# A change to a kernel

A Trainium2 kernel in raw Bass. Each change is traced through the code before it is run; then its result is given, and at the end why.

## The inputs

From the reference program:

~~~python
kernel_name = 'mk_vit_tower_postln_d1_tok_img768_r4_138674'
~~~

The reference program's inputs, by name, type and shape:

~~~text
x: float32 [8, 3, 512, 192]
L0_tok_freq_bands: float32 [6]
L0_tok_W: float32 [192, 6912]
L0_attn_w_qkv: float32 [576, 192]
L0_attn_b_qkv: float32 [576]
L0_attn_w_proj: float32 [192, 192]
L0_attn_b_proj: float32 [192]
L0_ffn_gate_w: float32 [8, 192]
L0_ffn_w13: float32 [8, 1024, 192]
L0_ffn_w2: float32 [8, 192, 512]
L0_ffn_norm_w: float32 [8, 192]
~~~

## The kernel

This version passes the check below. Parts that the changes do not touch are left out, as marked.

~~~python
from contextlib import ExitStack
import concourse.bass as bass
from concourse import mybir
F32 = mybir.dt.float32
F32R = mybir.dt.float32r
U32 = mybir.dt.uint32
ALU = mybir.AluOpType
ACT = mybir.ActivationFunctionType
AX = mybir.AxisListType
P = 128
BATCHES = 8
SEQ = 512
TILES = SEQ // P
TOKENS = BATCHES * SEQ
D = 192
HALF = D // 2
VALUES = 3 * D
BANDS = 6
XCHUNKS = 5
# ... lines 20 to 26 stand in the diff
SLOTS = E * CAP
ROW = D + 1
NOWHERE = 1 << 20
ROUND = 12582912.0
TWO_PI = 6.283185
# ... lines 32 to 42 stand in the diff
def place(i, u):
    if isinstance(i, int) and i == 0:
        return (1 + u) % 2, (1 + u) // 2
    return (u + 1) % 2, UNITS // 2 * i + (1 - TAIL_UNITS + u) // 2
def first_a(i):
# ... lines 48 to 56 stand in the diff
    with ExitStack() as keep:
        sb = lambda name, shape: keep.enter_context(nc.sbuf_tensor(name, shape, F32))
# ... lines 59 to 70 stand in the diff
        sem = lambda name: ctx.enter_context(nc.semaphore(name))
        wk = sb("wk", [P, KTILES, D])
        fb = sb("fb", [P, 9])
        xt = sb("xt", [P, XCHUNKS, SEQ])
        turn = sb("turn", [P, RING_T, SEQ])
        frac = sb("frac", [P, RING_T, SEQ])
# ... lines 77 to 94 stand in the diff
        mv = sb("mv", [P, TILES, 2])
        rstd = sb("rstd", [P, TILES])
        h1 = sb("h1", [P, TILES, D])
# ... lines 98 to 101 left out
        gw = sb("gw", [HALF, 2, E])
        lg = sb("lg", [P, TILES, E])
# ... lines 104 to 107 left out
        both = sb("both", [P, TILES, E])
# ... lines 109 to 117 left out
        pair = [ps(f"pair{j}", [P, 2, 512]) for j in range(2)]
        psO = ps("psO", [P, 512])
        psM = ps("psM", [P, 512])
        loaded = sem("loaded")
# ... lines 122 to 126 left out
        preset = sem("preset")
        turn_in, frac_in = sem("turn_in"), sem("frac_in")
        sine_arg, cosine_arg = sem("sine_arg"), sem("cosine_arg")
        feat_in, feat_free = sem("feat_in"), sem("feat_free")
# ... lines 131 to 138 stand in the diff
        h1_in, h1_saved, z_free = sem("h1_in"), sem("h1_saved"), sem("z_free")
        ss_in, rz_in = sem("ss_in"), sem("rz_in")
        picks_in, z_in = sem("picks_in"), sem("z_in")
        scattered = sem("scattered")
        norm_step, tail_step = sem("norm_step"), sem("tail_step")
# ... lines 144 to 151 stand in the diff
            return pair[p]
        def has_left(eng, i, u):
            p, n = place(i, u)
            eng.wait_ge(left[p], n + 2)
        @block.sync
        def _(sp):
            per = KTILES // WPIECES
            sp.dma_start(xt[:, 0, :], x[0, :, 0, :]).then_inc(x_in[0], 16)
            for j in range(WPIECES):
                sp.dma_start(wk[:, j * per:(j + 1) * per, :], wtok[:, j * per:(j + 1) * per, :]).then_inc(wk_in[j], 16)
# ... lines 162 to 168 stand in the diff
            rows = buf.rearrange("(p s) d -> p (s d)", p=P)
            n = 20 * ROW
            for j in range(SLOTS // P // 20):
                sp.dma_start(rows[:, j * n:(j + 1) * n],
                             pr[:, :, :, :].rearrange("p a b s -> p (a b s)")[:, 0:n]).then_inc(filled, 16)
            rows = ybuf.rearrange("(p s) d -> p (s d)", p=P)
            n = QUADS * SEQ
            for j in range(8):
                sp.dma_start(rows[:, j * n:(j + 1) * n],
                             osb[:, :, :].rearrange("p q s -> p (q s)")).then_inc(filled, 16)
            def load_x(bt):
                for c in range(XCHUNKS):
                    last = min(6 * (c + 1), ANGLES)
                    sp.wait_ge(turn_in, (bt - 1) * ANGLES + last)
                    sp.wait_ge(frac_in, (bt - 1) * ANGLES + last)
                    sp.dma_start(xt[:, c, :], x[bass.ds(bt, 1), :, c, :].rearrange("a p s -> (a p) s")).then_inc(x_in[c], 16)
            def save_h1(j):
                sp.wait_ge(h1_in, j + 1)
                sp.dma_start(h1d[bass.ds(j, 1)].rearrange("a p n -> (a p) n"),
                             h1[:, :, :].rearrange("p t d -> p (t d)")).then_inc(h1_saved, 16)
# ... lines 189 to 194 left out
            sp.wait_ge(h1_saved, (BATCHES + 1) * 16)
        @block.vector
        def _(dve):
            def band(a):
                return (a // BANDS, a % BANDS) if a < 4 * BANDS else (4, BANDS + a - 4 * BANDS)
            def turns(bt, a):
# ... lines 201 to 205 left out
                nc.vector.tensor_scalar(turn[:, a % RING_T, :], xt[:, c, :], fb[:, f:f + 1], ROUND,
                                        ALU.mult, ALU.add).then_inc(turn_in, 1)
            def angle(bt, a):
                if a == 0:
                    turns(bt, 0)
                s = a % RING_T
                dve.wait_ge(turn_in, bt * ANGLES + a + 1)
                dve.wait_ge(frac_in, bt * ANGLES + a + 1)
                nc.vector.scalar_tensor_tensor(out=frac[:, s, :], in0=turn[:, s, :], scalar=ROUND,
                                               in1=frac[:, s, :], op0=ALU.subtract,
                                               op1=ALU.subtract).then_inc(sine_arg, 1)
                if a + 1 < ANGLES:
                    turns(bt, a + 1)
# ... lines 219 to 227 stand in the diff
                nc.vector.stream_shuffle(den[:, :], osb[:, q, :], [16 + m % 16 for m in range(32)]).then_inc(norm_step, 1)
# ... lines 229 to 235 stand in the diff
                steps = [0]
                def step(ins):
                    steps[0] += 1
# ... lines 239 to 241 left out
                p = filled_up(dve, i, u0)
                dve.wait_ge(hres_in, j + 1)
                nc.vector.tensor_tensor(r[:, :, :], p[:, :, :].rearrange("p b (t n) -> p (b t) n", n=256)[:, :, 0:D],
                                        hres[:, :, :], ALU.add).then_inc(left[place(i, u0)[0]], 1)
# ... lines 246 to 249 left out
                dve.sem_inc(alone, 1)
# ... lines 251 to 253 left out
                for a in T_ANGLES[0]:
                    ahead(a)
                dve.wait_ge(rstd_in, j + 1)
                dve.wait_ge(h1_saved, j * 16 + 16)
                for t in range(TILES):
# ... lines 259 to 265 stand in the diff
                dve.wait_ge(z_free, j + 1)
                for t in range(TILES):
                    nc.vector.tensor_scalar(z[:, t, :, 0:D], h1[:, t, :].unsqueeze(1).to_broadcast([P, TOPK, D]),
                                            rz[:, t:t + 1], 2.0, ALU.mult, ALU.mult)
                step(nc.vector.tensor_scalar(z[:, :, :, D].bitcast(U32),
                                             dst[:, :].rearrange("p (t k) -> p t k", k=TOPK), 0.0, None, ALU.add))
                after_step()
                step(nc.vector.tensor_scalar(dst[:, :], dst[:, :], float(SEQ * TOPK), None, ALU.add))
                p = filled_up(dve, i, u0 + 2)
                nc.vector.tensor_copy(lg[:, :, :], p[:, 0, 0:TILES * E].rearrange("p (t e) -> p t e", e=E)
                                      ).then_inc(left[place(i, u0 + 2)[0]], 1)
                has_left(dve, i, u0 + 2)
                dve.sem_inc(alone, 1)
# ... lines 279 to 281 left out
                dve.sem_inc(alone, 1)
# ... lines 283 to 299 left out
                dve.sem_inc(picks_in, 1)
# ... lines 301 to 303 left out
                nc.vector.tensor_copy(posx[:, :, :], p[:, 0, 0:TILES * E].rearrange("p (t e) -> p t e", e=E)
                                      ).then_inc(left[place(i, u0 + 3)[0]], 1)
# ... lines 306 to 317 left out
                step(nc.vector.tensor_tensor(sidx_f[:, :], pos[:, :], base[:, :], ALU.add))
                after_step()
                step(nc.vector.tensor_tensor(sidx[:, :], sidx_f[:, :], far[:, :], ALU.add))
                after_step()
                dve.sem_inc(z_in, 1)
                for a in T_ANGLES[3]:
                    ahead(a)
                assert steps[0] == TAIL_STEPS, steps[0]
            def attention(i, bt, has_tail=True):
# ... lines 327 to 357 stand in the diff
                    w = first_a(i) + u
                    p = filled_up(dve, i, w)
                    nc.vector.tensor_reduce(mx[:, t:t + 2, hd], p[:, :, :], AX.X, ALU.max
                                            ).then_inc(left[place(i, w)[0]], 1)
# ... lines 362 to 368 stand in the diff
            nc.vector.memset(osb[:, :, :], 0.0).then_inc(fills, 1)
            dve.wait_ge(fills, 2)
            nc.vector.memset(pr[:, :, :, :].rearrange("p a b s -> p (a b s)")[:, 0:20 * ROW]
# ... lines 372 to 403 stand in the diff
            attention(BATCHES - 1, None)
            normalise(BATCHES - 1, QUADS - 1)
            tail(BATCHES - 1, BATCHES - 1, UNITS - 1, None)
        @block.scalar
        def _(act):
            def product(bt, a):
# ... lines 410 to 414 left out
                nc.scalar.activation(frac[:, a % RING_T, :], xt[:, c, :], ACT.Copy,
                                     scale=fb[:, f:f + 1]).then_inc(frac_in, 1)
            def features(bt, a):
                s = a % RING_T
                act.wait_ge(sine_arg, bt * ANGLES + a + 1)
                act.wait_ge(feat_free, bt * KTILES + 2 * a + 1)
                nc.scalar.activation(feat[:, 2 * a % RING_F, :], frac[:, s, :], ACT.Sin,
                                     scale=-TWO_PI).then_inc(feat_in, 1)
                act.wait_ge(cosine_arg, bt * ANGLES + a + 1)
                act.wait_ge(feat_free, bt * KTILES + 2 * a + 2)
                nc.scalar.activation(feat[:, (2 * a + 1) % RING_F, :], turn[:, s, :], ACT.Sin,
                                     bias=cst[:, C_HPI:C_HPI + 1], scale=-TWO_PI).then_inc(feat_in, 1)
                if a + RING_T < ANGLES:
                    product(bt, a + RING_T)
            def embedding_leaves(bt):
# ... lines 430 to 434 left out
                nc.scalar.activation(h[:, :, :], tokacc[:, :, 0:D], ACT.Copy).then_inc(h_in, 1)
            def tail(j, bt):
                ahead = lambda a: bt is not None and a + 2 < ANGLES and features(bt, a + 2)
                for a in T_ANGLES[0]:
                    ahead(a)
                act.wait_ge(h1_in, j + 1)
                act.wait_ge(z_free, j + 1)
                for t in range(TILES):
                    last = nc.scalar.activation(z[:, t, 0, 0:D], h1[:, t, :], ACT.Square, accum_out=ss[:, t:t + 1])
                last.then_inc(ss_in, 1)
                for gap in T_ANGLES[1:]:
                    for a in gap:
# ... lines 447 to 476 stand in the diff
                        ahead(a)
# ... lines 478 to 484 stand in the diff
                    nc.scalar.activation(osb[:, q, :], psO[:, :], ACT.Copy).then_inc(osb_in, 1)
                ub = first_b(i, bt is not None)
                for n in range(NPV):
                    act.wait_ge(pr_free, i * NPV + n + 1)
                    for j in range(2):
                        u = ub + 2 * n + j
                        p = filled_up(act, i, u)
                        nc.scalar.activation(pr[:, n % 2, 2 * j:2 * j + 2, :], p[:, :, :], ACT.Exp,
                                             scale=HD ** -0.5).then_inc(left[place(i, u)[0]], 1)
                    if n % TILES == 0 and n > 0:
                        leave(n // TILES - 1)
                leave(QUADS - 1)
            act.dma_start(fb[:, :], fband).then_inc(fband_in, 16)
            act.dma_start(cst[:, :], consts).then_inc(const_in, 16)
            act.wait_ge(fband_in, 16)
            for a in range(RING_T):
                product(0, a)
# ... lines 502 to 510 stand in the diff
            attention(BATCHES - 1, None)
            tail(BATCHES - 1, None)
        @block.tensor
        def _(pe):
# ... lines 515 to 526 left out
            def pair_free(i, u):
                p, n = place(i, u)
                pe.wait_ge(left[p], n + 1)
                return pair[p]
            def transposes(src, p):
# ... lines 532 to 535 left out
                last.then_inc(full, 1)
            def tail(j, i, u0, bt):
                angle = lambda a: bt is not None and embed(bt, a)
                pe.wait_ge(onorm_in, j * QUADS + QUADS)
                p = pair_free(i, u0)
# ... lines 541 to 547 stand in the diff
                    angle(a)
                pe.wait_ge(h1_in, j + 1)
                transposes(h1, pair_free(i, u0 + 1))
                for a in T_ANGLES[1]:
                    angle(a)
                has_left(pe, i, u0 + 1)
# ... lines 554 to 560 stand in the diff
                    angle(a)
                pe.wait_ge(picks_in, j + 1)
                p = pair_free(i, u0 + 3)
                nc.tensor.matmul(p[:, 0, 0:TILES * E], cst[:, C_UP:C_UP + P],
                                 both[:, :, :].rearrange("p t e -> p (t e)"), start=True, stop=False)
                nc.tensor.matmul(p[:, 0, 0:TILES * E], cst[:, C_ONE:C_ONE + P],
                                 run[:, 0:TILES, :].rearrange("p t e -> p (t e)"), start=False, stop=True).then_inc(full, 1)
                for a in T_ANGLES[3]:
# ... lines 569 to 602 stand in the diff
                        angle(a)
                has_left(pe, i, first_a(i) + A_UNITS - 1)
                for t in range(TILES):
                    last = nc.tensor.matmul(psM[HALF:P, t * P:(t + 1) * P], mx[:, t, :], ident, start=True, stop=True)
                last.then_inc(mrow_full, 1)
                if bt is not None:
                    pe.wait_ge(h_in, bt + 1)
                    transposes(h, pair_free(i, first_a(i) + A_UNITS))
                pe.wait_ge(mrow_in, i + 1)
                ub = first_b(i, bt is not None)
                def weigh(n):
                    q, t = n // TILES, n % TILES
                    has_left(pe, i, ub + 2 * n)
                    has_left(pe, i, ub + 2 * n + 1)
                    if t == 0 and not (isinstance(i, int) and i * QUADS + q == 0):
                        pe.wait_ge(osb_in, i * QUADS + q)
                    for j in range(4):
                        last = nc.tensor.matmul(psO[32 * j:32 * j + 32, :], v[:, t, 4 * q + j, :], pr[:, n % 2, j, :],
                                                start=(t == 0), stop=(t == TILES - 1))
# ... lines 622 to 634 stand in the diff
                weigh(NPV - 1)
            pe.sem_inc(feat_free, RING_F)
# ... lines 637 to 645 stand in the diff
            attention(0, 1, has_tail=False)
            with pe.Fori(1, BATCHES - 1) as i:
                has_left(pe, i - 1, UNITS - B_UNITS - 1)
                attention(i, i + 1)
            has_left(pe, BATCHES - 2, UNITS - B_UNITS - 1)
# ... lines 651 to 653 left out
        def _(pool):
            nhalf = cst[:, C_NHALF:C_NHALF + TILES]
            def keep_h(i):
                pool.wait_ge(h_in, i + 1)
                pool.sem_inc(alone, 1)
                nc.gpsimd.tensor_copy(hres[:, :, :], h[:, :, :]).then_inc(hres_in, 1)
            def tail(j):
                pool.wait_ge(var_in, j + 1)
                pool.sem_inc(alone, 1)
                nc.gpsimd.tensor_scalar(rstd[:, :], mv[:, :, 1], 1e-5, None, ALU.add).then_inc(pool_step, 1)
# ... lines 664 to 666 left out
                pool.sem_inc(alone, 1)
                nc.gpsimd.tensor_scalar(rz[:, :], ss[:, :], 4.0 / D, 1e-6, ALU.mult, ALU.add).then_inc(pool_step, 1)
                pool.wait_ge(pool_step, j * POOL_STEPS + 2)
                nc.gpsimd.tensor_tensor(rz[:, :], rz[:, :], nhalf, ALU.pow).then_inc(rz_in, 1)
            def scatter(j):
                pool.wait_ge(z_in, j + 1)
                pool.sem_inc(alone, 1)
# ... lines 674 to 681 left out
                pool.sem_inc(z_free, 1)
            pool.sem_inc(z_free, 1)
# ... lines 684 to 692 left out
def experts(nc, nw, w13, w2, buf, ybuf, h1d, cst, h1_all, cw, gap_all, kept_all):
    NG, GS = 5, 2 * P
    CH = HID // P
    PG = 2 * NG
    NT = BATCHES * TILES
    with ExitStack() as ctx:
        sb = lambda name, shape, dt=F32: ctx.enter_context(nc.sbuf_tensor(name, shape, dt))
        ps = lambda name, shape: ctx.enter_context(nc.psum_tensor(name, shape, F32))
        sem = lambda name: ctx.enter_context(nc.semaphore(name))
# ... lines 702 to 742 left out
        def _(sp):
            def weights(ep, p):
                if not (isinstance(ep, int) and ep == 0):
                    sp.wait_ge(wl_in, 3 * (2 * ep + p) - 3)
                sp.dma_start(w13r[p][:, :, :], w13[bass.ds(2 * ep + p, 1)].rearrange("a p k n -> (a p) k n")).then_inc(w_in[p], 16)
                sp.dma_start(w2r[p][:, :, :], w2[bass.ds(2 * ep + p, 1)].rearrange("a p k n -> (a p) k n")).then_inc(w_in[p], 16)
            def rows(ep, m):
                if m >= NG or not (isinstance(ep, int) and ep == 0):
                    sp.wait_ge(y_out[(m + 1) % 2], 32 * (NG * ep + (m - NG) // 2 + 1))
# ... lines 752 to 754 left out
            def pair(ep, first=False):
                for m in range(PG):
# ... lines 757 to 759 left out
                    if first and m == 4:
                        sp.dma_start(h1_all[:, :, :].rearrange("p (i t) d -> p i (t d)", t=TILES),
                                     h1d.rearrange("i p n -> p i n")).then_inc(h1_got, 16)
            sp.dma_start(nws[:, :, :], nw).then_inc(nw_in, 16)
# ... lines 764 to 769 left out
        def _(pe):
# ... lines 771 to 778 left out
            def hidden(ep, m):
# ... lines 780 to 783 left out
                for c in range(CH):
                    pe.wait_ge(g_free, (ep * PG + m) * CH + c + 1)
                    for j in range(2):
                        cols = slice(j * HID + c * P, j * HID + (c + 1) * P)
                        terms = [(w, zz, k) for w, zz in ((w13h, zh), (w13l, zh), (w13h, zl)) for k in range(2)]
# ... lines 789 to 792 left out
            def output(ep, m):
# ... lines 794 to 796 left out
                for s in range(2):
                    terms = [(a, w, c) for c in range(CH) for a, w in ((ah, w2h), (ah, w2l), (al, w2h))]
# ... lines 799 to 802 left out
            def pair(ep, more, first=False):
# ... lines 804 to 823 left out
        def _(act):
            def split(ep, p, x):
                raw, hi, _, scale = pieces(p, (nwp, nwq)[p])[x]
# ... lines 827 to 831 left out
                nc.scalar.activation(hi, raw, ACT.Copy, scale=scale).then_inc(wh_in, 1)
            def group(ep, m):
# ... lines 834 to 836 left out
                nc.scalar.activation(zh[m % 2][:, :, :], psT[m % 2][0:HALF, :, :], ACT.Copy).then_inc(zh_in, 1)
            def high(ep, m, c):
# ... lines 839 to 841 left out
                nc.scalar.activation(ah[m % 2][:, c, :], av[:, c, :], ACT.Copy).then_inc(ah_in, 1)
            def leave(ep, m):
# ... lines 844 to 846 left out
                nc.scalar.activation(ysb[m % 2][:, :, :], psY[m % 2][:, :, 0:D], ACT.Copy).then_inc(y_in, 1)
            def pair(ep, more, first=False):
# ... lines 849 to 867 left out
            act.sem_inc(y_in, 2)
            nc.scalar.activation(second[:, :], gap_all[:, :], ACT.Exp).then_inc(exp_in, 1)
# ... lines 870 to 878 left out
        def _(dve):
# ... lines 880 to 885 left out
            def split(ep, p, x):
                if x == 0:
                    scale_of(ep, p)
                raw, hi, lo, scale = pieces(p, (nwp, nwq)[p])[x]
                dve.wait_ge(wh_in, (2 * ep + p) * 3 + x + 1)
                nc.vector.scalar_tensor_tensor(out=lo, in0=raw, scalar=scale, in1=hi.bitcast(F32), op0=ALU.mult,
                                               op1=ALU.subtract).then_inc(wl_in, 1)
            def group(ep, m):
                dve.wait_ge(zh_in, ep * PG + m + 1)
                nc.vector.tensor_tensor(zl[m % 2][:, :, :], psT[m % 2][0:HALF, :, :], zh[m % 2][:, :, :].bitcast(F32),
                                        ALU.subtract).then_inc(zl_in, 1)
            def low(ep, m, c):
                dve.wait_ge(ah_in, (ep * PG + m) * CH + c + 1)
                nc.vector.tensor_tensor(al[m % 2][:, c, :], av[:, c, :], ah[m % 2][:, c, :].bitcast(F32),
                                        ALU.subtract).then_inc(al_in, 1)
            def pair(ep, more):
                for m in range(PG):
# ... lines 903 to 905 left out
                    for c in range(CH):
# ... lines 907 to 910 left out
                        nc.vector.tensor_tensor(av[:, c, :], sg[:, c, :], psG[c][:, 1, :], ALU.mult).then_inc(av_in, 1)
                        dve.wait_ge(av_in, n + 1)
                        dve.sem_inc(g_free, 1)
# ... lines 914 to 919 left out
            dve.sem_inc(g_free, CH)
            dve.sem_inc(al_in, 1)
            dve.sem_inc(zl_in, 2)
# ... lines 923 to 945 left out
        def _(pool):
            def write(ep, m):
                pool.wait_ge(y_in, ep * PG + m + 3)
                pool.sem_inc(scaled, 1)
# ... lines 950 to 963 left out
            for s in range(2):
                pool.wait_ge(y_out[s], 32 * NG * E // 2)
def combine(nc, ybuf, out, cst, h1_all, cw):
    with ExitStack() as ctx:
        sb = lambda name, shape, dt=F32: ctx.enter_context(nc.sbuf_tensor(name, shape, dt))
        sem = lambda name: ctx.enter_context(nc.semaphore(name))
# ... lines 970 to 983 left out
        def _(sp):
            for b in range(BATCHES):
                sp.dma_start(f[:, b, :, :, :].rearrange("p t k d -> p t (k d)"),
                             ybuf.rearrange("(b t p k) d -> b p t (k d)", t=TILES, p=P, k=TOPK)[b]).then_inc(got[b], 16)
            for b in range(BATCHES):
                sp.wait_ge(res_in, b + 1)
                sp.dma_start(out[b].rearrange("(t p) d -> p t d", p=P), res[:, b, :, :]).then_inc(written, 16)
            sp.wait_ge(written, BATCHES * 16)
        @block.vector
        def _(dve):
            def normal(b):
                dve.wait_ge(rstd_in, b + 1)
                nc.vector.scalar_tensor_tensor(out=shift[:, b, :], in0=mv[:, b, :, 0], scalar=-1.0,
                                               in1=rstd[:, b, :], op0=ALU.mult, op1=ALU.mult).then_inc(shift_in, 1)
# ... lines 998 to 1023 left out
        def _(pool):
            for b in range(BATCHES):
                pool.wait_ge(var_in, b + 1)
                nc.gpsimd.tensor_scalar(rstd[:, b, :], mv[:, b, :, 1], 1e-5, None, ALU.add).then_inc(pool_step, 1)
# ... lines 1028 to 1031 left out
        def _(act):
            for b in range(BATCHES):
                act.wait_ge(shift_in, b + 1)
                for t in range(TILES):
                    last = nc.scalar.activation(res[:, b, t, :], r[:, b, t, :], ACT.Identity,
                                                scale=rstd[:, b, t:t + 1], bias=shift[:, b, t:t + 1])
                last.then_inc(res_in, 1)
def _layout(x, L0_tok_freq_bands, L0_tok_W, L0_attn_w_qkv, L0_attn_b_qkv, L0_attn_w_proj, L0_attn_b_proj,
# ... lines 1040 to 1053 left out
    for n in range(ANGLES):
        for s in range(2):
# ... lines 1056 to 1058 left out
            else:
                m = n - 4 * BANDS
                wk[2 * n + s, :64] = w[4 * P:, s, 2 * m]
# ... lines 1062 to 1071 stand in the diff
    pw[:, :, :HD] = wp.T.reshape(QUADS, 4, HD, D)
    pw[0, 0, HD] = bp
    a["wproj"] = np.ascontiguousarray(pw.reshape(QUADS, P, D).transpose(1, 0, 2))
    a["gate"] = np.ascontiguousarray(np.asarray(L0_ffn_gate_w).T.reshape(2, HALF, E).transpose(1, 0, 2))
# ... lines 1076 to 1087 stand in the diff
    a["consts"] = c
    return a
def kernel(**inputs):
# ... lines 1091 to 1099 left out
    build(nc, out=out, **aps)
    r = _run(nc, [{f"in_{n}": a for n, a in laid.items()}], core_ids=[0])
    return r.results[0]["out_0_dram"]
~~~

## The check

Each version is built for the chip and then run in the instruction-level simulator with its race detector on. The run must end, and the outputs must be finite and agree with the reference within bounds. A version can fail by a data race, a semaphore race, a deadlock, NaN or inf, wrong values, a read of memory that it has not written, or a refusal by the build. The simulator fills memory that was never written with NaN and refuses most reads of bytes that still belong to an earlier tile.

## Change 1, to the kernel above

~~~diff
--- before.py
+++ after.py
@@ -20,7 +20,7 @@
 ANGLES = 4 * BANDS + BANDS // 2
 KTILES = 2 * ANGLES
 HEADS, HD = 12, 16
-GROUPS = 4
+GROUPS = 6
 QUADS = 3
 E, TOPK, HID = 8, 2, 512
 CAP = 1280
@@ -32,11 +32,13 @@
 HALF_PI = 1.5707963
 RING_F, RING_T = 6, 3
 WPIECES = 9
-P_UNITS, TAIL_UNITS, A_UNITS, B_UNITS = 5, 4, 24, 24
+P_UNITS, TAIL_UNITS, A_UNITS, B_UNITS = 9, 4, 24, 24
+QS, KS = 3, 6
 UNITS = P_UNITS + TAIL_UNITS + A_UNITS + 1 + B_UNITS
 NPV = QUADS * TILES
-T_ANGLES = [[0, 1], [2], [3], []]
-A_FIRST = 4
+P_ANGLES = {5: [0], 8: [1]}
+T_ANGLES = [[2], [3], [4], []]
+A_FIRST = 5
 def a_angles(u):
     n = ANGLES - A_FIRST
     return [A_FIRST + k for k in range(u * n // A_UNITS, (u + 1) * n // A_UNITS)]
@@ -48,9 +50,9 @@
     return P_UNITS + (0 if isinstance(i, int) and i == 0 else TAIL_UNITS)
 def first_b(i, more):
     return first_a(i) + A_UNITS + (1 if more else 0)
-C_ID, C_UP, C_ONE, C_IOTA, C_SEL, C_HPI, C_NHALF, C_DST = 0, 128, 256, 384, 392, 393, 394, 398
-C_ALL = 406
-def build(nc, x, fband, wtok, wqkv, wproj, gate, nw, w13, w2, consts, out):
+C_ID, C_UP, C_ONE, C_IOTA, C_MASK, C_HPI, C_NHALF, C_DST = 0, 128, 256, 384, 392, 394, 395, 399
+C_ALL = 407
+def build(nc, x, fband, wtok, wqkv, wproj, gate, nw, w13, w2, consts, spread, out):
     buf = nc.dram_tensor("slot_rows", (SLOTS, ROW), F32).ap()
     ybuf = nc.dram_tensor("pick_out", (TOKENS * TOPK, D), F32).ap()
     h1d = nc.dram_tensor("h1_rows", (BATCHES, P, TILES * D), F32).ap()
@@ -59,12 +61,12 @@
         cst = sb("cst", [P, C_ALL])
         gap_all = sb("gap_all", [P, BATCHES * TILES])
         kept_all = sb("kept_all", [P, BATCHES * TILES * TOPK])
-        tok_attention(nc, x, fband, wtok, wqkv, wproj, gate, consts, buf, ybuf, h1d, cst, gap_all, kept_all)
+        tok_attention(nc, x, fband, wtok, wqkv, wproj, gate, consts, spread, buf, ybuf, h1d, cst, gap_all, kept_all)
         h1_all = sb("h1_all", [P, BATCHES * TILES, D])
         cw = sb("cw", [P, BATCHES * TILES, TOPK])
         experts(nc, nw, w13, w2, buf, ybuf, h1d, cst, h1_all, cw, gap_all, kept_all)
         combine(nc, ybuf, out, cst, h1_all, cw)
-def tok_attention(nc, x, fband, wtok, wqkv, wproj, gate, consts, buf, ybuf, h1d, cst, gap_all, kept_all):
+def tok_attention(nc, x, fband, wtok, wqkv, wproj, gate, consts, spread, buf, ybuf, h1d, cst, gap_all, kept_all):
     with ExitStack() as ctx:
         sb = lambda name, shape, dt=F32: ctx.enter_context(nc.sbuf_tensor(name, shape, dt))
         ps = lambda name, shape: ctx.enter_context(nc.psum_tensor(name, shape, F32))
@@ -77,18 +79,21 @@
         feat = sb("feat", [P, RING_F, SEQ])
         h = sb("h", [P, TILES, D])
         hres = sb("hres", [P, TILES, D])
-        hT = sb("hT", [P, 2, SEQ])
-        wqk = sb("wqk", [P, 2, 2 * GROUPS * HALF + D])
-        qh = sb("qh", [P, GROUPS, SEQ], F32R)
-        ql = sb("ql", [P, GROUPS, SEQ], F32R)
-        kh = sb("kh", [HALF, 2, SEQ], F32R)
+        hTh = sb("hTh", [P, 2, SEQ], F32R)
+        hTl = sb("hTl", [HALF, 2, SEQ], F32R)
+        h1T = sb("h1T", [HALF, 2, SEQ])
+        wqh = sb("wqh", [HALF + 1, 2, 3 * D], F32R)
+        wql = sb("wql", [HALF + 1, 2, 3 * D], F32R)
+        spr = sb("spr", [HALF, 2, 3, 2, HALF], F32R)
+        high = sb("high", [HALF, 2, 2, SEQ], F32R)
+        low = sb("low", [HALF, 2, 2, SEQ], F32R)
+        qx = sb("qx", [P, GROUPS, SEQ], F32R)
         kx = sb("kx", [P, HEADS, SEQ], F32R)
         v = sb("v", [P, TILES, HEADS, 32])
         mx = sb("mx", [P, TILES, 32])
         pr = sb("pr", [P, 2, 4, SEQ])
         osb = sb("osb", [P, QUADS, SEQ])
         den = sb("den", [P, SEQ])
-        onorm = sb("onorm", [P, QUADS, SEQ])
         wp = sb("wp", [P, QUADS, D])
         r = sb("r", [P, TILES, D])
         stats = sb("stats", [P, TILES, 6])
@@ -131,8 +136,9 @@
         h_in, hres_in = sem("h_in"), sem("hres_in")
         full = sem("full")
         left = [sem(f"left{j}") for j in range(2)]
-        qh_in, kh_in, kh_free = sem("qh_in"), sem("kh_in"), sem("kh_free")
-        mrow_full, mrow_in = sem("mrow_full"), sem("mrow_in")
+        parts_in = sem("parts_in")
+        high_in, kx_in, hTh_in = sem("high_in"), sem("kx_in"), sem("hTh_in")
+        mrow_full, mrow_in, mrest_in = sem("mrow_full"), sem("mrow_in"), sem("mrest_in")
         pr_free = sem("pr_free")
         osb_in, onorm_in = sem("osb_in"), sem("onorm_in")
         var_in, rstd_in = sem("var_in"), sem("rstd_in")
@@ -144,8 +150,13 @@
         pool_step = sem("pool_step")
         alone = sem("alone")
         NORM_STEPS, TAIL_STEPS, POOL_STEPS = 2 * QUADS, 30, 2
+        PRESETS = 1 + HEADS + 1
         ident = cst[:, C_ID:C_ID + P]
+        wq_raw = z[0:HALF + 1, :, :, :].rearrange("p t k d -> p (t k d)")[:, 0:6 * D].rearrange("p (h n) -> p h n", h=2)
+        spread_raw = [b[0:HALF, :, :].rearrange("p t d -> p (t d)")[:, 0:6 * HALF] for b in (r, h1)]
         block = ctx.enter_context(nc.Block())
+        def heads(u, s):
+            return kx[0:HALF, 4 * u:4 * u + 4, :].rearrange("p (g s) n -> p g s n", s=2)[:, :, s, :]
         def filled_up(eng, i, u):
             p, n = place(i, u)
             eng.wait_ge(full, 2 * n + p + 1)
@@ -162,7 +173,9 @@
                 if j % 2 == 0 and j // 2 + 1 < XCHUNKS:
                     c = j // 2 + 1
                     sp.dma_start(xt[:, c, :], x[0, :, c, :]).then_inc(x_in[c], 16)
-            sp.dma_start(wqk[0:HALF + 1, :, :], wqkv).then_inc(loaded, 16)
+            sp.dma_start(wq_raw, wqkv).then_inc(loaded, 16)
+            for w in range(2):
+                sp.dma_start(spread_raw[w], spread[:, w * 6 * HALF:(w + 1) * 6 * HALF]).then_inc(loaded, 16)
             sp.dma_start(wp[:, :, :], wproj).then_inc(loaded, 16)
             sp.dma_start(gw[:, :, :], gate).then_inc(loaded, 16)
             sp.wait_ge(fills, 3)
@@ -219,9 +232,11 @@
                 dve.wait_ge(sine_arg, bt * ANGLES + a + 1)
                 nc.vector.tensor_scalar(turn[:, s, :].bitcast(U32), frac[:, s, :].bitcast(U32), 0x7FFFFFFF, None,
                                         ALU.bitwise_and).then_inc(cosine_arg, 1)
-            def transposed(i, u):
-                p = filled_up(dve, i, u)
-                nc.vector.tensor_copy(hT[0:HALF, :, :], p[0:HALF, :, :]).then_inc(left[place(i, u)[0]], 1)
+            def transposed(bt, p, pl):
+                nc.vector.tensor_copy(hTh[0:HALF, :, :], p[0:HALF, :, :]).then_inc(hTh_in, 1)
+                dve.wait_ge(hTh_in, bt + 1)
+                nc.vector.tensor_tensor(hTl[:, :, :], p[0:HALF, :, :], hTh[0:HALF, :, :].bitcast(F32),
+                                        ALU.subtract).then_inc(left[pl], 1)
             def normalise(i, q):
                 dve.wait_ge(osb_in, i * QUADS + q + 1)
                 dve.sem_inc(alone, 1)
@@ -229,7 +244,7 @@
                 dve.wait_ge(norm_step, i * NORM_STEPS + 2 * q + 1)
                 nc.vector.reciprocal(den[:, :], den[:, :]).then_inc(norm_step, 1)
                 dve.wait_ge(norm_step, i * NORM_STEPS + 2 * q + 2)
-                nc.vector.tensor_tensor(onorm[:, q, :], osb[:, q, :], den[:, :], ALU.mult).then_inc(onorm_in, 1)
+                nc.vector.tensor_tensor(osb[:, q, :], osb[:, q, :], den[:, :], ALU.mult).then_inc(onorm_in, 1)
                 dve.wait_ge(onorm_in, i * QUADS + q + 1)
             def tail(j, i, u0, bt):
                 ahead = lambda a: bt is not None and a + 2 < ANGLES and angle(bt, a + 2)
@@ -259,7 +274,8 @@
                     last = nc.vector.tensor_scalar(h1[:, t, :], r[:, t, :], mv[:, t, 0:1], rstd[:, t:t + 1],
                                                    ALU.subtract, ALU.mult)
                 last.then_inc(h1_in, 1)
-                transposed(i, u0 + 1)
+                p = filled_up(dve, i, u0 + 1)
+                nc.vector.tensor_copy(h1T[:, :, :], p[0:HALF, :, :]).then_inc(left[place(i, u0 + 1)[0]], 1)
                 for a in T_ANGLES[1]:
                     ahead(a)
                 dve.wait_ge(rz_in, j + 1)
@@ -327,31 +343,30 @@
                 ahead = lambda a: bt is not None and a + 2 < ANGLES and angle(bt, a + 2)
                 if has_tail:
                     normalise(i - 1, QUADS - 1)
-                for u in range(2):
-                    p = filled_up(dve, i, u)
-                    dve.wait_ge(qh_in, i * 2 + u + 1)
-                    nc.vector.tensor_tensor(ql[0:HALF, 2 * u:2 * u + 2, :], p[0:HALF, :, :],
-                                            qh[0:HALF, 2 * u:2 * u + 2, :].bitcast(F32),
-                                            ALU.subtract).then_inc(left[place(i, u)[0]], 1)
-                for u in range(2):
-                    p = filled_up(dve, i, 2 + u)
-                    dve.wait_ge(kh_in, i * 2 + u + 1)
-                    for g in range(2):
-                        for j in range(3):
-                            rows = slice(32 * j, 32 * j + 32)
-                            last = nc.vector.scalar_tensor_tensor(
-                                out=kx[rows, 3 * (2 * u + g) + j, :], in0=kh[rows, g, :].bitcast(F32),
-                                scalar=cst[rows, C_SEL:C_SEL + 1], in1=p[rows, g, :], op0=ALU.mult, op1=ALU.add)
-                    last.then_inc(left[place(i, 2 + u)[0]], 1)
-                    has_left(dve, i, 2 + u)
-                    dve.sem_inc(kh_free, 1)
                 if bt is not None:
                     angle(bt, 0)
                     angle(bt, 1)
+                for w in range(2):
+                    p = filled_up(dve, i, w)
+                    dve.wait_ge(high_in, i * 2 + w + 1)
+                    nc.vector.tensor_tensor(low[:, w, :, :], p[0:HALF, :, :], high[:, w, :, :].bitcast(F32),
+                                            ALU.subtract).then_inc(left[place(i, w)[0]], 1)
+                for u in range(QS, P_UNITS):
+                    if u < KS and u % 2:
+                        p = filled_up(dve, i, u)
+                        nc.vector.tensor_copy(qx[0:HALF, 2 * (u - QS):2 * (u - QS) + 2, :], p[0:HALF, :, :]
+                                              ).then_inc(left[place(i, u)[0]], 1)
+                    if u >= KS:
+                        p = filled_up(dve, i, u)
+                        dve.wait_ge(kx_in, i * 3 + u - KS + 1)
+                        nc.vector.tensor_scalar(heads(u - KS, 1), p[0:HALF, :, :], cst[0:HALF, C_MASK + 1:C_MASK + 2],
+                                                None, ALU.mult).then_inc(left[place(i, u)[0]], 1)
+                    for a in P_ANGLES.get(u, []):
+                        ahead(a)
                 if has_tail:
                     tail(i - 1, i, P_UNITS, bt)
                 else:
-                    for a in range(A_FIRST):
+                    for a in [a for gap in T_ANGLES for a in gap]:
                         ahead(a)
                 for u in range(A_UNITS):
                     hd, t = u // 2, 2 * (u % 2)
@@ -362,7 +377,11 @@
                     for a in a_angles(u):
                         ahead(a)
                 if bt is not None:
-                    transposed(i, first_a(i) + A_UNITS)
+                    u = first_a(i) + A_UNITS
+                    transposed(bt, filled_up(dve, i, u), place(i, u)[0])
+                dve.wait_ge(mrow_in, i + 1)
+                nc.vector.tensor_copy(qx[HALF:P, 2:GROUPS, :], qx[HALF:P, 0, :].bitcast(F32).unsqueeze(1)
+                                      .to_broadcast([P - HALF, GROUPS - 2, SEQ])).then_inc(mrest_in, 1)
                 for q in range(QUADS - 1):
                     normalise(i, q)
             nc.vector.memset(pr[:, :, :, :], 0.0).then_inc(fills, 1)
@@ -372,32 +391,28 @@
                              .rearrange("p (s d) -> p s d", d=ROW)[:, :, D].bitcast(U32), NOWHERE).then_inc(fills, 1)
             dve.sem_inc(left[0], 1)
             dve.sem_inc(left[1], 1)
-            dve.sem_inc(kh_free, 1)
             dve.sem_inc(h1_saved, 16)
             dve.wait_ge(fband_in, 16)
             for a in range(ANGLES):
                 angle(0, a)
-                if a == 3:
-                    nc.vector.memset(ql[:, :, :].bitcast(F32), 0.0)
-                    nc.vector.memset(kx[:, :, :].bitcast(F32), 0.0).then_inc(preset, 1)
                 if a == 6:
-                    nc.vector.memset(hT[HALF:P, :, :], 1.0)
                     nc.vector.memset(v[:, :, :, :], 1.0)
                     nc.vector.memset(run[:, 0, :], 0.0)
                     nc.vector.memset(mx[:, :, :], 0.0).then_inc(preset, 1)
                 if a >= 8 and a < 8 + HEADS:
                     if a == 8:
-                        dve.wait_ge(preset, 2)
                         dve.wait_ge(const_in, 16)
+                        nc.vector.tensor_copy(hTh[HALF:P, 0, :], cst[HALF:P, C_ONE:C_ONE + 1].to_broadcast([P - HALF, SEQ]))
                         nc.vector.tensor_copy(dst[:, :], cst[:, C_DST:C_DST + TILES * TOPK])
                     hd = a - 8
                     nc.vector.tensor_copy(kx[HALF:P, hd, :],
                                           cst[HALF:P, C_ID + HALF + hd:C_ID + HALF + hd + 1].to_broadcast([P - HALF, SEQ])
                                           ).then_inc(preset, 1)
-            dve.wait_ge(preset, 2 + HEADS)
-            p = pair[0]
+            dve.wait_ge(parts_in, 1)
+            nc.vector.tensor_tensor(wql[:, :, :], wq_raw, wqh[:, :, :].bitcast(F32), ALU.subtract).then_inc(preset, 1)
+            dve.wait_ge(preset, PRESETS)
             dve.wait_ge(full, 1)
-            nc.vector.tensor_copy(hT[0:HALF, :, :], p[0:HALF, :, :]).then_inc(left[0], 1)
+            transposed(0, pair[0], 0)
             attention(0, 1, has_tail=False)
             with dve.Fori(1, BATCHES - 1) as i:
                 attention(i, i + 1)
@@ -447,30 +462,37 @@
                         ahead(a)
             def attention(i, bt, has_tail=True):
                 ahead = lambda a: bt is not None and a + 2 < ANGLES and features(bt, a + 2)
-                for u in range(2):
-                    p = filled_up(act, i, u)
-                    nc.scalar.activation(qh[0:HALF, 2 * u:2 * u + 2, :], p[0:HALF, :, :], ACT.Copy).then_inc(qh_in, 1)
-                for u in range(2):
-                    p = filled_up(act, i, 2 + u)
-                    act.wait_ge(kh_free, i * 2 + u + 1)
-                    nc.scalar.activation(kh[:, :, :], p[0:HALF, :, :], ACT.Copy).then_inc(kh_in, 1)
                 if bt is not None:
                     for a in range(RING_T):
                         product(bt, a)
-                p = filled_up(act, i, 4)
+                    features(bt, 0)
+                for w in range(2):
+                    p = filled_up(act, i, w)
+                    nc.scalar.activation(high[:, w, :, :], p[0:HALF, :, :], ACT.Copy).then_inc(high_in, 1)
+                p = filled_up(act, i, 2)
                 nc.scalar.activation(v[:, 0:2, :, 0:HD],
                                      p[:, 0, :].rearrange("p (t n) -> p t n", n=256)[:, :, 0:D]
                                      .rearrange("p t (h d) -> p t h d", d=HD), ACT.Copy)
                 nc.scalar.activation(v[:, 2:4, :, 0:HD],
                                      p[:, 1, :].rearrange("p (t n) -> p t n", n=256)[:, :, 0:D]
-                                     .rearrange("p t (h d) -> p t h d", d=HD), ACT.Copy).then_inc(left[place(i, 4)[0]], 1)
+                                     .rearrange("p t (h d) -> p t h d", d=HD), ACT.Copy).then_inc(left[place(i, 2)[0]], 1)
                 if bt is not None:
-                    features(bt, 0)
                     features(bt, 1)
+                for u in range(QS, P_UNITS):
+                    if u < KS and u % 2 == 0:
+                        p = filled_up(act, i, u)
+                        nc.scalar.activation(qx[0:HALF, 2 * (u - QS):2 * (u - QS) + 2, :], p[0:HALF, :, :], ACT.Copy
+                                             ).then_inc(left[place(i, u)[0]], 1)
+                    if u >= KS:
+                        p = filled_up(act, i, u)
+                        nc.scalar.activation(heads(u - KS, 0), p[0:HALF, :, :], ACT.Copy,
+                                             scale=cst[0:HALF, C_MASK:C_MASK + 1]).then_inc(kx_in, 1)
+                    for a in P_ANGLES.get(u, []):
+                        ahead(a)
                 if has_tail:
                     tail(i - 1, bt)
                 else:
-                    for a in range(A_FIRST):
+                    for a in [a for gap in T_ANGLES for a in gap]:
                         ahead(a)
                 for u in range(A_UNITS):
                     for a in a_angles(u):
@@ -478,7 +500,7 @@
                 if bt is not None:
                     embedding_leaves(bt)
                 act.wait_ge(mrow_full, i + 1)
-                nc.scalar.activation(qh[HALF:P, :, :], psM[HALF:P, :].unsqueeze(1).to_broadcast([P - HALF, GROUPS, SEQ]),
+                nc.scalar.activation(qx[HALF:P, 0:2, :], psM[HALF:P, :].unsqueeze(1).to_broadcast([P - HALF, 2, SEQ]),
                                      ACT.Copy, scale=-1.0).then_inc(mrow_in, 1)
                 def leave(q):
                     act.wait_ge(pr_free, i * NPV + TILES * (q + 1) + 2)
@@ -502,9 +524,15 @@
             act.wait_ge(const_in, 16)
             for a in range(ANGLES):
                 features(0, a)
+                if a == 12:
+                    act.wait_ge(loaded, 16 * 5)
+                    nc.scalar.activation(wqh[:, :, :], wq_raw, ACT.Copy).then_inc(parts_in, 1)
+                    for w in range(2):
+                        nc.scalar.activation(spr[:, w, :, :, :].rearrange("p j h n -> p (j h n)"), spread_raw[w],
+                                             ACT.Copy).then_inc(parts_in, 1)
             embedding_leaves(0)
             act.wait_ge(filled, 16 * 12)
-            act.wait_ge(preset, 2 + HEADS)
+            act.wait_ge(preset, PRESETS)
             attention(0, 1, has_tail=False)
             with act.Fori(1, BATCHES - 1) as i:
                 attention(i, i + 1)
@@ -541,7 +569,7 @@
                 for t in range(TILES):
                     for q in range(QUADS):
                         last = nc.tensor.matmul(p[:, t // 2, (t % 2) * 256:(t % 2) * 256 + D],
-                                                onorm[:, q, t * P:(t + 1) * P], wp[:, q, :],
+                                                osb[:, q, t * P:(t + 1) * P], wp[:, q, :],
                                                 start=(q == 0), stop=(q == QUADS - 1))
                 last.then_inc(full, 1)
                 for a in T_ANGLES[0]:
@@ -554,7 +582,7 @@
                 p = pair_free(i, u0 + 2)
                 for t in range(TILES):
                     for k in range(2):
-                        last = nc.tensor.matmul(p[:, 0, t * E:(t + 1) * E], hT[0:HALF, k, t * P:(t + 1) * P], gw[:, k, :],
+                        last = nc.tensor.matmul(p[:, 0, t * E:(t + 1) * E], h1T[:, k, t * P:(t + 1) * P], gw[:, k, :],
                                                 start=(k == 0), stop=(k == 1))
                 last.then_inc(full, 1)
                 for a in T_ANGLES[2]:
@@ -569,34 +597,48 @@
                     angle(a)
             def attention(i, bt, has_tail=True):
                 angle = lambda a: bt is not None and embed(bt, a)
-                for u in range(4):
+                terms = [(w, hh, k) for w, hh in ((wqh, hTh), (wql, hTh), (wqh, hTl)) for k in range(2)]
+                rows_of = lambda hh, k: slice(0, HALF + 1 if k == 0 and hh is hTh else HALF)
+                for w in range(2):
+                    p = pair_free(i, w)
+                    for g in range(2):
+                        cols = slice(w * D + g * HALF, w * D + (g + 1) * HALF)
+                        for n, (ww, hh, k) in enumerate(terms):
+                            last = nc.tensor.matmul(p[0:HALF, g, :], ww[rows_of(hh, k), k, cols], hh[rows_of(hh, k), k, :],
+                                                    start=(n == 0), stop=(n == 5))
+                    last.then_inc(full, 1)
+                p = pair_free(i, 2)
+                for t in range(TILES):
+                    for n, (ww, hh, k) in enumerate(terms):
+                        last = nc.tensor.matmul(p[:, t // 2, (t % 2) * 256:(t % 2) * 256 + D],
+                                                hh[rows_of(hh, k), k, t * P:(t + 1) * P],
+                                                ww[rows_of(hh, k), k, 2 * D:3 * D], start=(n == 0), stop=(n == 5))
+                last.then_inc(full, 1)
+                for u in range(QS, P_UNITS):
+                    w, first = (0, QS) if u < KS else (1, KS)
+                    has_left(pe, i, w)
                     p = pair_free(i, u)
-                    for g in range(2):
-                        cols = slice((2 * u + g) * HALF, (2 * u + g + 1) * HALF)
-                        nc.tensor.matmul(p[0:HALF, g, :], wqk[0:HALF + 1, 0, cols], hT[0:HALF + 1, 0, :], start=True, stop=False)
-                        last = nc.tensor.matmul(p[0:HALF, g, :], wqk[0:HALF, 1, cols], hT[0:HALF, 1, :],
+                    for s in range(2):
+                        g = 2 * (u - first) + s
+                        nc.tensor.matmul(p[0:HALF, s, :], spr[:, w, g % 3, 0, :], high[:, w, g // 3, :],
+                                         start=True, stop=False)
+                        last = nc.tensor.matmul(p[0:HALF, s, :], spr[:, w, g % 3, 1, :], low[:, w, g // 3, :],
                                                 start=False, stop=True)
                     last.then_inc(full, 1)
-                vcols = slice(2 * GROUPS * HALF, 2 * GROUPS * HALF + D)
-                p = pair_free(i, 4)
-                for t in range(TILES):
-                    rows = slice(t * P, (t + 1) * P)
-                    o = p[:, t // 2, (t % 2) * 256:(t % 2) * 256 + D]
-                    nc.tensor.matmul(o, hT[0:HALF + 1, 0, rows], wqk[0:HALF + 1, 0, vcols], start=True, stop=False)
-                    last = nc.tensor.matmul(o, hT[0:HALF, 1, rows], wqk[0:HALF, 1, vcols], start=False, stop=True)
-                last.then_inc(full, 1)
+                    for a in P_ANGLES.get(u, []):
+                        angle(a)
                 if has_tail:
                     tail(i - 1, i, P_UNITS, bt)
                 else:
-                    for a in range(A_FIRST):
+                    for a in [a for gap in T_ANGLES for a in gap]:
                         angle(a)
-                has_left(pe, i, 2)
-                has_left(pe, i, 3)
+                has_left(pe, i, P_UNITS - 2)
+                has_left(pe, i, P_UNITS - 1)
                 for u in range(A_UNITS):
                     hd, t = u // 2, 2 * (u % 2)
                     p = pair_free(i, first_a(i) + u)
                     for s in range(2):
-                        last = nc.tensor.matmul(p[:, s, :], qh[0:HALF, hd // 3, (t + s) * P:(t + s + 1) * P],
+                        last = nc.tensor.matmul(p[:, s, :], qx[0:HALF, hd // 2, (t + s) * P:(t + s + 1) * P],
                                                 kx[0:HALF, hd, :], start=True, stop=True)
                     last.then_inc(full, 1)
                     for a in a_angles(u):
@@ -622,13 +664,14 @@
                     last.then_inc(pr_free, 1)
                 for n in range(NPV):
                     t = n % TILES
+                    if n == TILES:
+                        pe.wait_ge(mrest_in, i + 1)
                     for s in range(2):
                         p = pair_free(i, ub + 2 * n + s)
                         for m in range(2):
                             hd = 4 * (n // TILES) + 2 * s + m
-                            keys = kx[:, hd, t * P:(t + 1) * P]
-                            nc.tensor.matmul(p[:, m, :], keys, qh[:, hd // 3, :], start=True, stop=False)
-                            last = nc.tensor.matmul(p[:, m, :], keys, ql[:, hd // 3, :], start=False, stop=True)
+                            last = nc.tensor.matmul(p[:, m, :], kx[:, hd, t * P:(t + 1) * P], qx[:, hd // 2, :],
+                                                    start=True, stop=True)
                         last.then_inc(full, 1)
                     if n:
                         weigh(n - 1)
@@ -637,9 +680,10 @@
             pe.sem_inc(pr_free, 2)
             for a in range(ANGLES):
                 embed(0, a)
-            pe.wait_ge(loaded, 16 * 3)
+            pe.wait_ge(loaded, 16 * 5)
+            pe.wait_ge(parts_in, 3)
             pe.wait_ge(const_in, 16)
-            pe.wait_ge(preset, 2 + HEADS)
+            pe.wait_ge(preset, PRESETS)
             pe.wait_ge(h_in, 1)
             transposes(h, pair[0])
             pe.wait_ge(left[0], 2)
@@ -1062,10 +1106,8 @@
                 wk[2 * n + s, 64:] = w[4 * P:, s, 2 * m + 1]
     a["wtok"] = np.ascontiguousarray(wk.transpose(1, 0, 2))
     wq, bq = np.asarray(L0_attn_w_qkv), np.asarray(L0_attn_b_qkv)
-    cols = [np.repeat(np.arange(HEADS * HD).reshape(HEADS, 1, HD) + s * D, 2, axis=1).ravel() for s in range(2)]
-    cols = np.concatenate(cols + [np.arange(D) + 2 * D])
-    wt = np.zeros((HALF + 1, 2, len(cols)), wq.dtype)
-    wt[:HALF, 0], wt[:HALF, 1], wt[HALF, 0] = wq[cols, :HALF].T, wq[cols, HALF:].T, bq[cols]
+    wt = np.zeros((HALF + 1, 2, 3 * D), wq.dtype)
+    wt[:HALF, 0], wt[:HALF, 1], wt[HALF, 0] = wq[:, :HALF].T, wq[:, HALF:].T, bq
     a["wqkv"] = wt
     wp, bp = np.asarray(L0_attn_w_proj), np.asarray(L0_attn_b_proj)
     pw = np.zeros((QUADS, 4, 32, D), wp.dtype)
@@ -1076,12 +1118,20 @@
     a["nw"] = np.ascontiguousarray(np.asarray(L0_ffn_norm_w).T.reshape(2, HALF, E).transpose(1, 0, 2))
     a["w13"] = np.ascontiguousarray(np.asarray(L0_ffn_w13).transpose(0, 2, 1).reshape(E, 2, HALF, 2 * HID).transpose(0, 2, 1, 3))
     a["w2"] = np.ascontiguousarray(np.asarray(L0_ffn_w2).transpose(0, 2, 1).reshape(E, HID // P, P, D).transpose(0, 2, 1, 3))
+    sp = np.zeros((HALF, 2, 3, 2, 2, 3, HD), np.float32)
+    for j in range(3):
+        for s in range(2):
+            for d in range(HD):
+                for part in range(3):
+                    sp[(2 * j + s) * HD + d, 0, j, int(part == 2), s, part, d] = 1.0
+                    sp[(2 * j + s) * HD + d, 1, j, int(part == 1), s, part, d] = 1.0
+    a["spread"] = sp.reshape(HALF, 12 * HALF)
     c = np.zeros((P, C_ALL), np.float32)
     c[:, C_ID:C_ID + P] = np.eye(P)
     c[:, C_UP:C_UP + P] = np.triu(np.ones((P, P)), 1)
     c[:, C_ONE:C_ONE + P] = 1.0
     c[:, C_IOTA:C_IOTA + E] = np.arange(E)
-    c[:, C_SEL] = np.where(np.arange(P) % 32 < HD, 0.0, -1.0)
+    c[:HALF // 2, C_MASK], c[HALF // 2:, C_MASK + 1] = 1.0, 1.0
     c[:, C_NHALF:C_NHALF + TILES] = -0.5
     c[:, C_HPI] = HALF_PI
     c[:, C_DST:C_DST + TILES * TOPK] = 2 * np.arange(P)[:, None] + np.array([2 * P * t + k for t in range(TILES) for k in range(TOPK)])
~~~

### Trace

1. The hunks in order.
- Constants: `GROUPS` 6, `P_UNITS` 9, `P_ANGLES`, shifted `T_ANGLES`, `A_FIRST` 5, and new `cst` columns.
- Signatures: `spread` is added.
- Buffers: `hT, wqk, qh, ql, kh, onorm` go. `hTh, hTl, h1T, wqh, wql, spr, high, low, qx` come.
- Semaphores: `parts_in, high_in, kx_in, hTh_in, mrest_in`; `PRESETS` = 14; raw views over `z`, `r`, `h1`.
- SP: three loads into those views.
- DVE: split `transposed`, in-place `normalise`, `h1T`, new P units, max rows copied to `qx[HALF:P, 2:6]`, new presets.
- ACT: `high`, masked `kx`, part of `qx`, rounding at `a == 12`.
- PE: three-term products, spreading matmuls, single score matmuls.
- Host: plain `wqkv`, `spread`, mask columns.

2. Space. In bytes per partition: `cst` 1628, `gap_all` 128, `kept_all` 256, `wk` 41472, `fb` 36, `xt` 10240, `turn` and `frac` 12288, `feat` 12288, `h` and `hres` 6144. That is 84480. `hTh`, `hTl`, `h1T` add 12288; `wqh`, `wql`, `spr` 13824; `high`, `low` 16384; `qx` 12288; `kx` 24576, giving 163840. `v` 6144, `mx` 512, `pr` 16384, `osb` 6144, `den` 2048, `wp` 2304, `r` 3072, `stats`, `mv`, `rstd` 144, `h1` 3072 give 203664. `z`, if `[P,4,2,193]` as its uses show, adds 6176: 209840. The Trainium skill gives about 208 KiB usable, so about 3,000 bytes remain. The rest are router tensors of 16 to 256 bytes each (`lg`, `both`, `run`, `dst`, `gw`); their declarations are partly left out. Around twenty such fit. Tight, but no overflow is shown.

3. Do the pair slots still follow each other? `UNITS` = 9+4+24+1+24 = 62. Batch 0 uses u = 0..57, slots 1..58. For i=1, u=0: p=1, n=31+(-3)//2=29, slot 59. For u=1: p=0, n=30, slot 60. `has_left(pe, i - 1, UNITS - B_UNITS - 1)` uses u=37: at i=1 n=17, p=0. Batch 0's own transpose is u=33: (34%2, 17), the same slot. Continuous.

4. Raw weights. The view of `z` has 1544 floats and needs 1152; those of `r` and `h1` have 768 and need 576. There are five `loaded` DMAs, and ACT waits `16 * 5`, the full count. DVE reads `wq_raw` after `parts_in` 1, which is ordered after ACT's wait. Could a tail overwrite `z` early? ACT waits `preset` 14, which includes the `wql` write. Could DVE write `r` or `h1` while ACT still copies `spread_raw`? DVE waits only `parts_in` 1 directly, but PE waits `parts_in` 3 before `transposes(h, pair[0])`, and DVE then waits `full` 1. Ordered.

5. Presets: one at `a == 6`, twelve at a = 8..19, one for `wql`: 14. The removed `dve.wait_ge(preset, 2)` protected a `kx` memset that is gone too. Who now writes `kx[0:HALF]`? Units 6, 7, 8 write heads 0-3, 4-7, 8-11 in both parities, full width. `kx[HALF:P]` has the identity column per head. `hTh` row 96 of half 0 is set at `a == 8`, before the incrementing `kx` copy on DVE. `hTh[HALF:P, 1]` is unwritten, but `rows_of` gives 96 rows for k=1. PE first reads `qx[HALF:P]` in B units. No unwritten read.

6. Values. `high[:, w, g]` holds columns `w*D+g*96`, six heads. Group g reads block `g // 3` with j = `g % 3`, rows `(2j+s)*16+d`, and emits rows `s*48+part*16+d`. Query parts are (high, high, low) and key parts (high, low, high), so the dot product is hh+hl+lh. Mask column 392 keeps rows 0..47 and column 393 rows 48..95. `heads(u, s)` picks heads 4u+2g+s, of group 2u+g, matching `qx[:, hd // 2]`. Constants end at 399+8 = 407. The projection sums W_h·h_h + W_l·h_h + W_h·h_l, with row 96 carrying the bias high and low exactly against 1. The dropped product is low by low.

7. Two readers of a PSUM bank collide by the Trainium skill's PSUM page unless ordered. Units 0, 1: DVE waits `high_in` i*2+w+1 before reading. Units 6..8: DVE waits `kx_in` i*3+u-5, so 1, 2, 3 at i=0 and 22, 23, 24 at i=7. Units 3, 5 are DVE only; units 2, 4 ACT only. `psM` is read by ACT only. Each unit gives one `left` increment, after the last reader. Closed.

8. PE readiness. Units 3..5 wait `has_left(pe, i, 0)`, units 6..8 `has_left(pe, i, 1)`; each comes from the `low` write, itself after `high_in`. Before A units PE waits units 7 and 8. Unit 4's `qx` is in unit 8's count on the same pair, and unit 6 is an earlier DVE op. In V, each 256-column group opens and closes before its bank mate starts, so clearing bits hurts no open sum.

9. Can the angle ring lock? The feature ring has six free slots, so features 0, 1, 2 need no embed of this batch. ACT runs `features(bt, 0)` before unit 0; it needs DVE's `angle(bt, 0)`, which comes before DVE's unit 0 and needs only `product`, already issued. `normalise(i - 1, 2)` before it needs ACT's `leave(2)`, issued in the previous batch. After u=5 ACT issues features(2) and PE embed(0); after u=8 ACT needs embed(0) for features(3). `features(4)` in tail gap 0 needs embed(1), which PE issues after unit 8 with features(1) made after unit 2. DVE's angle(2) issues turns(3), needing features(0), done. Angles 0, 1, then 2, 3, 4, then 5..26 cover 27 once. No cycle.

10. Overwrites. Does `transposed(bt)` overwrite `hTh` in use? Its `full` comes after PE's units 0..2 of that batch and all A units, and PE matmuls complete in order. `hTh_in` reaches bt+1 once per batch before `hTl` reads back. `h1T` is written after `full` of u0+1, later than the previous gate matmuls, and read after `has_left`.

11. In-place `osb`. Shuffle and reciprocal finish through `norm_step` before the multiply. PE's tail waits `onorm_in` 3(j+1) and reads `osb` before the next batch's A and B units; ACT rewrites `osb` in `leave`, after a `pr_free` of those B units. The initial fill DMAs from `osb` are covered by `filled` 16*12. Ordered.

12. Max rows. ACT writes groups 0, 1 and raises `mrow_in`. DVE waits it and copies to groups 2..5. PE's n = 0..3 use heads 0..3, groups 0 and 1; at n=4 it waits `mrest_in`. ACT's next write follows a `mrow_full` that PE issues after that wait. DVE's next P writes touch rows 0..95 only. Closed.

13. Legality. The float32r operands are all written as F32R by ACT or DVE, and PSUM writes stay fp32. DVE ops take at most one PSUM tensor, e.g. `p` with `hTh`. Partition starts of the changed operands are 0 or 96. The Trainium skill does not list a float32r rule against 96 stationary columns or 97 rows.

14. No fault was found. The riskiest access is the DVE write of `r` and `h1` over the raw spread matrices, closed by `pe.wait_ge(parts_in, 3)` ahead of `full` 1; the thin space margin and the unstated float32r shapes remain as residual risk. The forecast is that the version ends with correct values.

Verdict before the run: it passes the check (chance of passing: 83 in 100).

### Result

The version passed the check.

## Why change 1 passed

A near version failed with a data race:

~~~text
PsumBankConflict: PSUM bank conflict (core 0): DVE READ(psM) and the earlier Activation READ(psM) both use PSUM bank 7, partitions 96-127, and nothing orders them: the earlier instruction is Activation instruction #178 and engine DVE is only synchronized with Activation instructions through #177.
Prior Instruction I-2134 : ACT Activation wait:S[mrow_full]>=1 out=[dt.float32r@qx_set+294912:[[3072, 32], [1, 1024]]] in=[dt.float32@psM_set+49152:[[512, 32], [0, 2], [1, 512]], 0, -1, 0] func=ActivationFunctionType.Copy  update:S[mrow_in]++1
[cut]
~~~

From that version to this one:

~~~diff
--- before.py
+++ after.py
@@ -380,8 +380,7 @@
                     u = first_a(i) + A_UNITS
                     transposed(bt, filled_up(dve, i, u), place(i, u)[0])
-                dve.wait_ge(mrow_full, i + 1)
-                nc.vector.tensor_scalar(qx[HALF:P, 2:GROUPS, :],
-                                        psM[HALF:P, :].unsqueeze(1).to_broadcast([P - HALF, GROUPS - 2, SEQ]),
-                                        -1.0, None, ALU.mult).then_inc(mrest_in, 1)
+                dve.wait_ge(mrow_in, i + 1)
+                nc.vector.tensor_copy(qx[HALF:P, 2:GROUPS, :], qx[HALF:P, 0, :].bitcast(F32).unsqueeze(1)
+                                      .to_broadcast([P - HALF, GROUPS - 2, SEQ])).then_inc(mrest_in, 1)
                 for q in range(QUADS - 1):
                     normalise(i, q)
~~~

The easiest place to break was the copy of the row of maxima into the six groups of `qx[HALF:P]`, which two engines now share. ScalarE reads `psM[HALF:P, :]`, writes groups 0 and 1 and raises `mrow_in`. VectorE waits `mrow_in` at `i + 1` and reads `qx[HALF:P, 0, :]`, which is SBUF, so ScalarE is the only reader of `psM`.

In the near version VectorE waited on `mrow_full`, the same event that releases ScalarE, and read `psM` itself. The message names that pair: "DVE READ(psM) and the earlier Activation READ(psM)", bank 7, partitions 96-127. The printed instruction is ScalarE's `ACT.Copy` with `wait:S[mrow_full]>=1`.

The rule is in the message and on the Trainium skill's PSUM page: two engines may not touch one bank and quadrant at once, reads against reads included.

The differing lines change two things that bear on the conflict. The wait moves to `mrow_in`, which puts VectorE behind ScalarE's read and write, and the source moves to SBUF. That wait is still needed, because VectorE now reads bytes that ScalarE writes. PE needs groups 2 to 5 only from `n == TILES`, where it waits `mrest_in`. The first four trips use heads 0 to 3, groups 0 and 1.

On a chip. No chip run of this version is shown, and a pass in the simulator leaves that open.

The trace in hindsight. The forecast was right. Steps 7 and 12 decided it: step 7 notes that "`psM` is read by ACT only", and step 12 follows `mrow_in` and `mrest_in` to the PE reads. Step 14 ranks another access as the riskiest, the write of `r` and `h1` over the raw spread matrices; the near run points to the maxima instead. Step 2 rests on left-out lines for `z` and the router tensors; its printed sums recount to 209840 bytes, with about 3,000 left. The result settles for the checker the doubts about space and about the float32r shapes, 96 stationary columns and 97 rows.

To carry over. When a copy out of PSUM is split between ScalarE and VectorE, check that the two reads of one bank and quadrant are ordered with each other, because a shared wait on the matmul does not order them, and neither does the fact that both only read.
